# Four peeled trips in the pair loops, the general path's node update moved onto the same helper, the zero fill of its sums counted on the scatter semaphore, and a capped path flag

A Trainium2 kernel in raw Bass, reviewed for correctness before it was run.

## The reference

~~~python
import numpy as np
import jax
import jax.numpy as jnp
def _softmax(x, axis=-1):
    return jax.nn.softmax(x, axis=axis)
def _gelu(x):
    return jax.nn.gelu(x, approximate=True)
def _silu(x):
    return jax.nn.silu(x)
def _sigmoid(x):
    return jax.nn.sigmoid(x)
def _layernorm(x, axis=-1, eps=1e-05):
    m = jnp.mean(x, axis=axis, keepdims=True)
    v = jnp.var(x, axis=axis, keepdims=True)
    return (x - m) / jnp.sqrt(v + eps)
def _scatter_add(tgt, idx, src, axis=0):
    return tgt.at[idx].add(src)
def _segment_sum(src, seg, n):
    return jax.ops.segment_sum(src, seg, n)
kernel_name = 'mk_gnn_preln_d1_gnn_r8_5211be'
def setup_inputs(seed: int=0):
    np.random.seed(seed)
    _w = jnp.asarray
    def _rec_inputs():
        import jax
        import jax.numpy as jnp
        _gk = jax.random.key(seed)
        x = -0.000202 + 1 * jax.random.normal(jax.random.fold_in(_gk, 1), (12500, 64), jnp.float32)
        src = jax.random.randint(jax.random.fold_in(_gk, 2), (400000,), 0, 12500, jnp.int32)
        dst = jax.random.randint(jax.random.fold_in(_gk, 3), (400000,), 0, 12500, jnp.int32)
        _o = jnp.argsort(dst, stable=True)
        src = src[_o]
        dst = dst[_o]
        edge_weight1 = 9.9816e-05 + 0.999782 * jax.random.normal(jax.random.fold_in(_gk, 12), (400000, 1), jnp.float32)
        return (x, src, dst, edge_weight1)
    x, src, dst, edge_weight1 = _rec_inputs()
    def _L0_gnn_setup():
        import jax, jax.numpy as jnp
        import numpy as np
        N = 12500
        E = 156250
        H = 64
        T = 2
        def _gru_cell(inp, h, Wih, bih, Whh, bhh):
            gi = inp @ Wih.T + bih
            gh = h @ Whh.T + bhh
            i_r, i_z, i_n = jnp.split(gi, 3, axis=1)
            h_r, h_z, h_n = jnp.split(gh, 3, axis=1)
            r = jax.nn.sigmoid(i_r + h_r)
            z = jax.nn.sigmoid(i_z + h_z)
            n = jnp.tanh(i_n + r * h_n)
            return (1.0 - z) * n + z * h
        key = jax.random.key(seed)
        ks = jax.random.split(key, 10)
        s = 0.1
        return {'x': jax.random.normal(ks[0], (N, H), dtype=jnp.float32), 'edge_index': jax.random.randint(ks[1], (2, E), 0, N, dtype=jnp.int64), 'edge_attr': jax.random.normal(ks[2], (E, 1), dtype=jnp.float32), 'msg_W': jax.random.normal(ks[3], (T, H, 2 * H + 1), dtype=jnp.float32) * s, 'msg_b': jax.random.normal(ks[4], (T, H), dtype=jnp.float32) * s, 'gru_Wih': jax.random.normal(ks[5], (T, 3 * H, H), dtype=jnp.float32) * s, 'gru_bih': jax.random.normal(ks[6], (T, 3 * H), dtype=jnp.float32) * s, 'gru_Whh': jax.random.normal(ks[7], (T, 3 * H, H), dtype=jnp.float32) * s, 'gru_bhh': jax.random.normal(ks[8], (T, 3 * H), dtype=jnp.float32) * s}
    _L0_gnn_all = _L0_gnn_setup()
    _L0_gnn_in = {k: v for k, v in _L0_gnn_all.items() if k in ('msg_W', 'msg_b', 'gru_Wih', 'gru_bih', 'gru_Whh', 'gru_bhh')}
    del _L0_gnn_all
    return {'x': x, 'src': src, 'dst': dst, 'edge_weight1': edge_weight1, 'L0_gnn_msg_W': _L0_gnn_in['msg_W'], 'L0_gnn_msg_b': _L0_gnn_in['msg_b'], 'L0_gnn_gru_Wih': _L0_gnn_in['gru_Wih'], 'L0_gnn_gru_bih': _L0_gnn_in['gru_bih'], 'L0_gnn_gru_Whh': _L0_gnn_in['gru_Whh'], 'L0_gnn_gru_bhh': _L0_gnn_in['gru_bhh']}
def reference(x, src, dst, edge_weight1, L0_gnn_msg_W, L0_gnn_msg_b, L0_gnn_gru_Wih, L0_gnn_gru_bih, L0_gnn_gru_Whh, L0_gnn_gru_bhh):
    import jax
    import jax.numpy as jnp
    def _L0_gnn_ref(x, edge_index, edge_attr, msg_W, msg_b, gru_Wih, gru_bih, gru_Whh, gru_bhh):
        import jax, jax.numpy as jnp
        import numpy as np
        N = 12500
        E = 156250
        H = 64
        T = 2
        def _gru_cell(inp, h, Wih, bih, Whh, bhh):
            gi = inp @ Wih.T + bih
            gh = h @ Whh.T + bhh
            i_r, i_z, i_n = jnp.split(gi, 3, axis=1)
            h_r, h_z, h_n = jnp.split(gh, 3, axis=1)
            r = jax.nn.sigmoid(i_r + h_r)
            z = jax.nn.sigmoid(i_z + h_z)
            n = jnp.tanh(i_n + r * h_n)
            return (1.0 - z) * n + z * h
        row, col = (edge_index[0], edge_index[1])
        num_rounds = msg_W.shape[0]
        for t in range(num_rounds):
            src = x[row]
            dest = x[col]
            m_input = jnp.concatenate([dest, src, edge_attr], axis=1)
            messages = m_input @ msg_W[t].T + msg_b[t]
            agg = jax.ops.segment_sum(messages, row, num_segments=x.shape[0])
            x = _gru_cell(agg, x, gru_Wih[t], gru_bih[t], gru_Whh[t], gru_bhh[t])
        return x
    edge_index = jnp.stack([src, dst])
    h = jnp.maximum(_layernorm(x, axis=-1), 0.0)
    x = x + _L0_gnn_ref(h, edge_index, edge_weight1, L0_gnn_msg_W, L0_gnn_msg_b, L0_gnn_gru_Wih, L0_gnn_gru_bih, L0_gnn_gru_Whh, L0_gnn_gru_bhh)
    return x
_drawn_inputs = setup_inputs
def setup_inputs(seed=0):
    import zlib
    import numpy as np
    out = dict(_drawn_inputs(seed))
    spreads = {}
    factors = {}
    for name, (base, spread) in spreads.items():
        noise = np.random.default_rng([zlib.crc32(name.encode()), seed]).standard_normal(out[name].shape)
        drawn = base * np.exp(spread * noise) if base else spread * noise
        out[name] = jnp.asarray(drawn.astype(out[name].dtype))
    for name, factor in factors.items():
        out[name] = (out[name] * factor).astype(out[name].dtype)
    return out
~~~

## The kernel before

This version passed the check below.

Parts that the change does not touch are left out, as marked.

~~~python
from contextlib import ExitStack
import concourse.bass as bass
from concourse import mybir
P = 128
F32 = mybir.dt.float32
F16 = mybir.dt.float16
BF16 = mybir.dt.bfloat16
I32 = mybir.dt.int32
ALU = mybir.AluOpType
ACT = mybir.ActivationFunctionType
AX = mybir.AxisListType
EPS = 1e-5
SLOTS = 64
BIG = 2048.0
LO = 2048.0
UJ = 4
NQ = 4
TENSOR_PATH, GENERAL_PATH = 0, 1
LAG = 2
class Chain:
    def __init__(self, engine, sem):
        self.engine, self.sem, self.at = engine, sem, 0
    def __call__(self, ins):
        self.at += 1
        ins.then_inc(self.sem, 1)
        self.engine.wait_ge(self.sem, self.at)
def wait(engine, sem, value):
    if not isinstance(value, int) or value > 0:
        engine.wait_ge(sem, value)
def past(i, n):
    return not isinstance(i, int) or i >= n
def in_pairs(engine, n, body):
    body(0, 0, 0)
    body(1, 1, 0)
    if n // 2 > 1:
        with engine.Fori(1, n // 2) as i:
            body(2 * i, 0, i)
            body(2 * i + 1, 1, i)
    if n % 2:
        body(n - 1, 0, n // 2)
def tiles_per_chunk(tiles, nodes, node_tiles):
    edges = tiles * P
    fits = [k for k in range(1, tiles + 1)
            if tiles % k == 0 and k * P * nodes <= 0.8 * P * edges and k * P <= 0.52 * SLOTS * node_tiles]
    return max(fits)
def split(t, a):
    return t.rearrange("p (a b) -> p a b", a=a)
def along(t, n):
    return t.rearrange("p (a o) -> p a o", o=1).broadcast_to([t.shape[0], t.shape[1], n])
def across(t, n):
    return t.rearrange("p (o b) -> p o b", o=1).broadcast_to([t.shape[0], n, t.shape[1]])
def build(nc, x, src, dst, attr, msg_W, msg_b, Wih, bih, Whh, bhh, out):
    N, H = x.shape
    E = src.shape[0]
    ROUNDS = msg_W.shape[0]
    NT = -(-N // P)
    NP = NT * P
    TAIL = N - (NT - 1) * P
    ET = E // P
    CT = tiles_per_chunk(ET, N, NT)
    C = ET // CT
    GT = max(k for k in range(1, CT + 1) if CT % k == 0 and k * NT <= 512)
    NG = CT // GT
    J = -(-C // 2)
    NU = -(-J // UJ)
    UQ = -(-NU // NQ)
    QC = UQ * UJ * 2
    assert E % P == 0 and H == 64 and NT % 2 == 0 and NU > (NQ - 1) * UQ and UQ >= LAG and N >= P
    HA = H + 2
    G = 3 * H
    SKIP = float(1 << 22)
    def pairs_of(u):
        return range(u * UJ, min(u * UJ + UJ, J))
    SUM_AT, TURN_AT, GATES_AT, SIGMOID_AT, TANH_AT = [min(k, NU - 2) for k in (3, 7, 11, 15, 1)]
    def units_of(q):
        return range(q * UQ, min(q * UQ + UQ, NU))
    with ExitStack() as ctx:
# ... lines 78 to 81 left out
        def sb(name, shape, dt=F32, scope=ctx):
            return scope.enter_context(nc.sbuf_tensor(unused(name), shape, dt))
        def ps(name, shape, dt=F32, scope=ctx):
            return scope.enter_context(nc.psum_tensor(unused(name), shape, dt))
        def sem(name):
            return ctx.enter_context(nc.semaphore(name))
        def dram(name, shape, dt=F32):
            return nc.dram_tensor(name, shape, dt, kind="Internal").ap()
# ... lines 90 to 104 left out
        def plain(ins):
            return ins.wait_op(begun, 1, "sem-ge")
        ones = sb("ones", [P, P])
        zeros = sb("zeros", [P, HA])
# ... lines 109 to 131 left out
        N_CONST, N_INPUTS, N_BIASES = 9, 16 * (4 + 2 * ROUNDS), 16 * 3 * ROUNDS
# ... lines 133 to 143 left out
        with nc.Block() as block:
            @block.sync
            def _(sp):
                with nc.allow_non_contiguous_dma(reason="small weights"):
# ... lines 148 to 158 left out
                    for r in range(ROUNDS):
                        sp.dma_start(w_node[HA - 1:HA, r, 0:G], bih[r:r + 1, :]).then_inc(biases, 16)
                        sp.dma_start(bias[HA - 1:HA, r, 0:2 * H], bhh[r:r + 1, 0:2 * H]).then_inc(biases, 16)
                        sp.dma_start(bias[HA - 1:HA, r, 3 * H:4 * H], bhh[r:r + 1, 2 * H:G]).then_inc(biases, 16)
# ... lines 163 to 344 left out
        with nc.Block() as block:
            @block.tensor
            def _(te):
                te.wait_ge(mats, 3)
                def place(c, b):
                    te.wait_ge(code_ready, c + 1)
                    te.wait_ge(attr_ready, c + 1)
                    te.wait_ge(onehot32_ready, c + 1)
                    wait(te, slots_kept, 2 * (c - 1))
                    for t in range(CT):
                        last = nc.tensor.matmul(ps_slots[b][:], placed_vals[b][:, t, :, :].rearrange("p v s -> p (v s)"),
                                                onehot32[b][:, t, :], start=(t == 0), stop=(t == CT - 1))
                    last.then_inc(slots_ps, 1)
                def body(c, b, half):
                    te.wait_ge(onehot_ready, c + 1)
                    wait(te, before_ready, c - 1)
                    for t in range(CT):
                        last = nc.tensor.matmul(ps_before[b], before16[:], onehot[b][:, t, :],
# ... lines 363 to 365 left out
                    for g in range(NG):
                        wait(te, top_ready, c * NG + g - 1)
                        n = (c * NG + g) % 2 if isinstance(c, int) else (b * NG + g) % 2
                        nc.tensor.matmul(ps_count[n], unit16[:], across(lanes_before[b][:], GT), start=True, stop=False)
                        nc.tensor.matmul(ps_count[n], lift[:], onehot[b][:, g * GT:(g + 1) * GT, :], start=False,
                                         stop=True).then_inc(count_ps, 1)
                    if past(c, 1):
                        place(c - 1, 1 - b)
                in_pairs(te, C, body)
                place(C - 1, (C - 1) % 2)
            @block.scalar
            def _(act):
                def keep(c, b, half):
                    act.wait_ge(slots_ps, c + 1)
                    lanes = slice(b * SLOTS, b * SLOTS + SLOTS)
                    plain(nc.scalar.activation(at_slot[lanes, bass.ds(half, 1), :].rearrange("p o s -> p (o s)"),
                                               ps_slots[b][0:SLOTS, :], ACT.Copy)).then_inc(slots_kept, 1)
                    plain(nc.scalar.activation(attr_slot[lanes, bass.ds(half, 1), :].rearrange("p o s -> p (o s)"),
                                               ps_slots[b][SLOTS:2 * SLOTS, :], ACT.Copy)).then_inc(slots_kept, 1)
                def body(c, b, half):
                    act.wait_ge(before_ps, c + 1)
                    wait(act, count_ps, (c - 1) * NG)
                    nc.scalar.activation(lanes_before[b][:], ps_before[b], ACT.Copy).then_inc(before_ready, 1)
                    wait(act, slots_ps, c - 1)
                    nc.scalar.activation(onehot32[b][:], onehot[b][:], ACT.Copy).then_inc(onehot32_ready, 1)
                    if past(c, 1):
                        keep(c - 1, 1 - b, half - 1 + b)
                in_pairs(act, C, body)
                keep(C - 1, (C - 1) % 2, (C - 1) // 2)
            @block.gpsimd
            def _(pool):
                def body(c, b, half):
                    pool.wait_ge(slot_ready, c + 1)
                    wait(pool, slots_ps, c - 1)
                    plain(nc.gpsimd.tensor_tensor(placed_vals[b][:, :, 1, :], slot1[b][:],
                                                  along(attr_e[:, bass.ds(c, 1), :].rearrange("p o t -> p (o t)"), SLOTS),
                                                  ALU.mult)).then_inc(attr_ready, 1)
                in_pairs(pool, C, body)
            @block.vector
            def _(dve):
                nc.vector.tensor_scalar(lift[:], ident[:], BIG, None, ALU.mult).then_inc(mats, 1)
                nc.vector.tensor_copy(unit16[:], ident[:]).then_inc(mats, 1)
                nc.vector.tensor_copy(before16[:], later[:]).then_inc(mats, 1)
                def hot(c, b):
                    wait(dve, count_ps, (c - 1) * NG)
                    wait(dve, onehot32_ready, c - 1)
                    nc.vector.tensor_tensor(onehot[b][:], across(iota[:, 0:NT], CT),
                                            along(tile_e[:, bass.ds(c, 1), :].rearrange("p o t -> p (o t)"), NT),
                                            ALU.is_equal).then_inc(onehot_ready, 1)
                def place(c, b):
                    wait(dve, attr_ready, c - 1)
                    nc.vector.tensor_tensor(slot1[b][:], across(iota[:, 0:SLOTS], CT), along(rank[b][:], SLOTS),
                                            ALU.is_equal).then_inc(slot_ready, 1)
                    dve.wait_ge(slot_ready, c + 1)
                    wait(dve, slots_ps, c - 1)
                    nc.vector.tensor_tensor(placed_vals[b][:, :, 0, :], slot1[b][:],
                                            along(code[:, bass.ds(c, 1), :].rearrange("p o t -> p (o t)"), SLOTS),
                                            ALU.mult).then_inc(code_ready, 1)
                def body(c, b, half):
                    hot(c, b)
                    if past(c, 1):
# ... lines 427 to 432 left out
                    dve.wait_ge(top_ready, (c + 1) * NG)
                    wait(dve, slot_ready, c - 1)
                    nc.vector.scalar_tensor_tensor(out=rank[b][:], in0=top[b][:], scalar=-BIG,
                                                   in1=twins[:, bass.ds(c, 1), :].rearrange("p o t -> p (o t)"),
                                                   op0=ALU.add, op1=ALU.add).then_inc(rank_ready, 1)
                    dve.wait_ge(rank_ready, c + 1)
                    wait(dve, worst_ready, c)
                    nc.vector.tensor_tensor(worst[:], worst[:], rank[b][:], ALU.max).then_inc(worst_ready, 1)
                in_pairs(dve, C, body)
# ... lines 442 to 452 left out
        with nc.Block() as block:
            @block.tensor
            def _(te):
                te.wait_ge(check_ready, 1)
                nc.tensor.transpose(ps_check[0:3, 0:P], check[:], ident[:]).then_inc(check_ps, 1)
                te.wait_ge(over_ready, 1)
                nc.tensor.matmul(ps_check[0:1, P:P + 1], over[:, 3:4], ones[0:3, 0:1], start=True, stop=True).then_inc(over_ps, 1)
            @block.vector
            def _(dve):
                step = Chain(dve, dve_check)
                step(nc.vector.tensor_reduce(check[:, 0:1], worst[:], AX.X, ALU.max))
                step(nc.vector.tensor_scalar(check[:, 0:1], check[:, 0:1], float(SLOTS - 1), None, ALU.subtract))
                step(nc.vector.tensor_scalar(check[:, 1:2], stray[:, 0:1], float(P - 1), None, ALU.subtract))
                nc.vector.tensor_scalar(check[:, 2:3], stray[:, 1:2], -1.0, None, ALU.mult).then_inc(check_ready, 1)
                dve.wait_ge(check_ps, 1)
                step(nc.vector.tensor_reduce(over[:, 2:3], ps_check[0:3, 0:P], AX.X, ALU.max))
                nc.vector.tensor_scalar(over[:, 3:4], over[:, 2:3], 0.0, None, ALU.is_gt).then_inc(over_ready, 1)
                dve.wait_ge(over_ps, 1)
                step(nc.vector.tensor_copy(misfit[:], ps_check[0:1, P:P + 1]))
        loop_scope.close()
        slot_i = sb("slot_i", [P, J, NT], I32, scope=slot_scope)
        dst_lane = sb("dst_lane", [P, J, NT], scope=slot_scope)
        lanes_T = [sb(f"lanes_T{b}", [NT, UJ * P], F16, scope=slot_scope) for b in pair]
        ps_lanes = [ps(f"ps_lanes{b}", [P, UJ * P], scope=slot_scope) for b in pair]
        unpacked = sem("unpacked")
        lanes_ps = sem("lanes_ps")
        lanes_ready = sem("lanes_ready")
        lanes_out = [sem(f"lanes_out{b}") for b in pair]
        dve_unpack = sem("dve_unpack")
        lane_i = at_slot[:].bitcast(I32)
        with nc.Block() as block:
            @block.vector
            def _(dve):
                step = Chain(dve, dve_unpack)
                step(nc.vector.tensor_scalar(at_slot[:], at_slot[:], -1.0, None, ALU.add))
                step(nc.vector.tensor_copy(slot_i[:], at_slot[:]))
                step(nc.vector.tensor_scalar(lane_i, slot_i[:], P - 1, None, ALU.bitwise_and))
# ... lines 490 to 493 left out
            def _(te):
                te.wait_ge(unpacked, 1)
                for u in range(NU):
                    wait(te, lanes_ready, u - 1)
                    for k, j in enumerate(pairs_of(u)):
                        last = nc.tensor.transpose(ps_lanes[u % 2][0:NT, k * P:(k + 1) * P], dst_lane[:, j, :], ident[:])
                    last.then_inc(lanes_ps, 1)
            @block.scalar
            def _(act):
                for u in range(NU):
                    act.wait_ge(lanes_ps, u + 1)
                    wait(act, lanes_out[u % 2], 16 * (u // 2))
                    n = len(pairs_of(u)) * P
                    nc.scalar.activation(lanes_T[u % 2][:, 0:n], ps_lanes[u % 2][0:NT, 0:n], ACT.Copy).then_inc(lanes_ready, 1)
            @block.sync
            def _(sp):
# ... lines 510 to 513 left out
                for b in pair:
                    wait(sp, lanes_out[b], 16 * ((NU + 1 - b) // 2))
        slot_scope.close()
        def only(bind, path):
            def bound(program):
                @bind
                def _(engine):
                    taken = engine.value_load(misfit[0:1, 0:1], min_val=0, max_val=1)
                    with engine.If(taken < 1 if path == TENSOR_PATH else taken > 0):
                        program(engine)
            return bound
        def windows_round(r, scope, rows_of):
# ... lines 526 to 532 left out
            with nc.Block() as block:
                @only(block.vector, TENSOR_PATH)
                def _(dve):
                    step = Chain(dve, dve_parts)
                    step(nc.vector.tensor_copy(parts[:, :, 0:H], h[:, :, 0:H]))
                    step(nc.vector.tensor_tensor(rest[:], h[:, :, 0:H], parts[:, :, 0:H], ALU.subtract))
                    nc.vector.tensor_scalar(parts[:, :, H:2 * H], rest[:], LO, None, ALU.mult).then_inc(parts_made, 1)
                @only(block.sync, TENSOR_PATH)
                def _(sp):
# ... lines 542 to 545 left out
                    with sp.Fori(0, C) as c:
                        at = sp.value_load(first[0:1, bass.ds(c, 1)], min_val=0, max_val=NP - P)
                        sp.dma_start(rows_of[:, bass.ds(c, 1), :].rearrange("p o f -> p (o f)"),
                                     parts_dram[bass.ds(at, P), :]).then_inc(windows_in, 16)
                    sp.wait_ge(windows_in, 16 * C)
            parts_scope.close()
        def sums_round(r, scope):
# ... lines 553 to 576 left out
            with nc.Block() as block:
                @only(block.sync, TENSOR_PATH)
                def _(sp):
                    def body(s, b, half):
                        for q in range(NQ):
                            wait(sp, dst1_ready, (s - 1) * NQ + q + 1)
                            n = min((q + 1) * QC, 2 * J) - q * QC
                            sp.dma_start(lanes[q][:, 0:n * SLOTS],
                                         lanes_dram[bass.ds(s, 1), q * QC * SLOTS:(q * QC + n) * SLOTS]
                                         .broadcast_to([P, n * SLOTS])).then_inc(lanes_in[q], 16)
                    in_pairs(sp, NT, body)
                @only(block.gpsimd, TENSOR_PATH)
                def _(pool):
                    if r:
                        return
                    def body(s, b, half):
                        own = lambda n: pool.wait_ge(pool_own, 5 * s + n)
                        wait(pool, scattered, (s - 1) * NU)
# ... lines 595 to 726 left out
                def _(dve):
                    def one_hots(s, q):
                        n = min((q + 1) * QC, 2 * J) - q * QC
                        dve.wait_ge(lanes_in[q], 16 * s + 16)
                        wait(dve, gathered, done_with(s, q))
                        nc.vector.tensor_scalar(dst1[q % 2][:, 0:n * SLOTS], lanes[q][:, 0:n * SLOTS], lane_no[:, 0:1], None,
                                                ALU.is_equal).then_inc(dst1_ready, 1)
                        wait(dve, scattered, done_with(s, q))
                        nc.vector.tensor_tensor(src1[q % 2][:, 0:n // 2, :], across(iota[:], n // 2),
                                                along(src_lane[:, q * QC // 2:q * QC // 2 + n // 2, bass.ds(s, 1)]
                                                      .rearrange("p j o -> p (j o)"), P),
                                                ALU.is_equal).then_inc(src1_ready, 1)
                    def current(k, b):
                        if r == 0:
                            dve.wait_ge(sums4_ready, k + 1)
                            plain(nc.vector.tensor_reduce(h[:, bass.ds(k, 1), H:H + 1],
                                                          sums4[b][:, 0:3].rearrange("p (o f) -> p o f", o=1),
                                                          AX.X, ALU.add)).then_inc(attr_sum, 1)
                            plain(nc.vector.tensor_copy(degree[:, bass.ds(k, 1)], sums4[b][:, 3:4])).then_inc(attr_sum, 1)
                            dve.wait_ge(attr_sum, 2 * k + 2)
                        wait(dve, turned, k - 1)
                        plain(nc.vector.tensor_copy(hcur[b][:].rearrange("p (o f) -> p o f", o=1),
                                                    h[:, bass.ds(k, 1), :])).then_inc(cur_ready, 1)
                    def gate_inputs(k, b):
                        dve.wait_ge(gates_ready, k + 1)
                        nc.vector.tensor_copy(gi[b][:], ps_gates[:, 0:G]).then_inc(gi_half, 1)
                        dve.wait_ge(gi_half, k + 1)
                        nc.vector.scalar_tensor_tensor(out=gi[b][:], in0=ps_gates[:, 4 * H:4 * H + G],
                                                       scalar=degree[:, bass.ds(k, 1)], in1=gi[b][:],
                                                       op0=ALU.mult, op1=ALU.add).then_inc(gi_ready, 1)
                    def tanh_inputs(k, b):
                        dve.wait_ge(rz_ready, k + 1)
                        nc.vector.tensor_tensor(tn[b][:], rz[b][:, 0:H], ps_gates[:, G:4 * H], ALU.mult).then_inc(tn_half, 1)
                        dve.wait_ge(tn_half, k + 1)
                        nc.vector.tensor_tensor(tn[b][:], tn[b][:], gi[b][:, 2 * H:G], ALU.add).then_inc(tn_ready, 1)
                    def mix(k, b):
                        dve.wait_ge(cand_ready, k + 1)
                        nc.vector.tensor_tensor(tn[b][:], hcur[b][:, 0:H], cand[b][:], ALU.subtract).then_inc(mixed, 1)
                        dve.wait_ge(mixed, 2 * k + 1)
                        nc.vector.tensor_tensor(tn[b][:], tn[b][:], rz[b][:, H:2 * H], ALU.mult).then_inc(mixed, 1)
                        dve.wait_ge(mixed, 2 * k + 2)
                        nc.vector.tensor_tensor(h[:, bass.ds(k, 1), 0:H], tn[b][:].rearrange("p (o f) -> p o f", o=1),
                                                cand[b][:].rearrange("p (o f) -> p o f", o=1), ALU.add).then_inc(h_new, 1)
                    nc.vector.memset(nothing[:], 0.0)
                    for k in range(4):
                        ins = nc.vector.memset(rows[k][:], 0.0)
                    ins.then_inc(rows_zero, 1)
                    def body(s, b, half):
                        one_hots(s, 0)
                        if past(s, 2):
# ... lines 777 to 793 left out
                    mix(NT - 1, b)
                    dve.wait_ge(h_new, NT)
        def general_round(r, scope):
            src_sb = sb("src_sb", [P, ET], I32, scope=scope)
# ... lines 798 to 819 left out
            h_got = sem(f"h_got{r}")
            before_got = sem(f"before_got{r}")
            srcT_ready = sem(f"srcT_ready{r}")
            put_ready = sem(f"put_ready{r}")
            group_sum = sem(f"group_sum{r}")
            after_ready = sem(f"after_ready{r}")
            put_done = sem(f"put_done{r}")
            dve_edge = sem(f"dve_edge{r}")
            N_OWN = 6
            with nc.Block() as block:
                @only(block.sync, GENERAL_PATH)
                def _(sp):
                    with nc.allow_non_contiguous_dma(reason="rows of nodes"):
                        sp.dma_start(src_sb[:], src.rearrange("(p t) -> p t", p=P)).then_inc(edges_in, 16)
                        sp.dma_start(dst_sb[:], dst.rearrange("(p t) -> p t", p=P)).then_inc(edges_in, 16)
                        sp.dma_start(attr_sb[:], attr.rearrange("(p t) o -> p (t o)", p=P)).then_inc(edges_in, 16)
                        sp.dma_start(h_dram.rearrange("(t p) f -> p t f", p=P), h[:, :, 0:H]).then_inc(stored, 16)
                        sp.dma_start(sums_dram.rearrange("(t p) f -> p t f", p=P),
                                     zeros[:].rearrange("p (o f) -> p o f", o=1).broadcast_to([P, NT, HA])).then_inc(stored, 16)
                    sp.wait_ge(stored, 32)
                @only(block.gpsimd, GENERAL_PATH)
                def _(pool):
                    pool.wait_ge(stored, 32)
                    last_node = pool.to_reg(N - 1)
                    with pool.Fori(0, ET) as i:
                        pool.wait_ge(now_ready, 3 * i + 3)
                        nc.gpsimd.indirect_dma_start(
                            out=payload[:, 0:H], out_offset=None, in_=h_dram,
                            in_offset=bass.IndirectOffsetOnAxis(ap=dst_now[:], axis=0)).wait_op(stored, 32, 'sem-ge').then_inc(h_got, 16)
                        pool.wait_ge(put_done, 16 * i)
                        nc.gpsimd.indirect_dma_start(
                            out=before[:], out_offset=None, in_=sums_dram,
                            in_offset=bass.IndirectOffsetOnAxis(ap=src_now[:], axis=0)).wait_op(stored, 32, 'sem-ge').then_inc(before_got, 16)
                        pool.wait_ge(put_ready, i + 1)
                        pool.wait_ge(after_ready, i + 1)
                        nc.gpsimd.indirect_dma_start(
                            out=sums_dram, out_offset=bass.IndirectOffsetOnAxis(ap=put_at[:], axis=0),
                            in_=after[:], in_offset=None, bounds_check=last_node, oob_is_err=False).wait_op(stored, 32, 'sem-ge').then_inc(put_done, 16)
                    pool.wait_ge(put_done, 16 * ET)
                @only(block.tensor, GENERAL_PATH)
                def _(te):
                    with te.Fori(0, ET) as i:
                        te.wait_ge(now_ready, 3 * i + 3)
                        nc.tensor.transpose(ps_a[:, 0:P], srcf[:].broadcast_to([P, P]), ident[:]).then_inc(srcT_ready, 1)
                        te.wait_ge(put_ready, i + 1)
                        te.wait_ge(h_got, 16 * i + 16)
                        nc.tensor.matmul(ps_b[:, 0:HA], same[:], payload[:], start=True, stop=True).then_inc(group_sum, 1)
                @only(block.vector, GENERAL_PATH)
                def _(dve):
                    dve.wait_ge(edges_in, 48)
                    nc.vector.memset(payload[:, HA - 1:HA], 1.0)
                    with dve.Fori(0, ET) as i:
                        dve.wait_ge(put_done, 16 * i)
                        nc.vector.tensor_copy(dst_now[:], dst_sb[:, bass.ds(i, 1)]).then_inc(now_ready, 1)
                        nc.vector.tensor_copy(src_now[:], src_sb[:, bass.ds(i, 1)])
                        nc.vector.tensor_copy(payload[:, H:H + 1], attr_sb[:, bass.ds(i, 1)]).then_inc(now_ready, 1)
                        nc.vector.tensor_copy(srcf[:], src_sb[:, bass.ds(i, 1)]).then_inc(now_ready, 1)
                        dve.wait_ge(now_ready, 3 * i + 3)
                        dve.wait_ge(srcT_ready, i + 1)
                        nc.vector.tensor_scalar(same[:], ps_a[:, 0:P], srcf[:, 0:1], None, ALU.is_equal).then_inc(dve_edge, 1)
                        dve.wait_ge(dve_edge, N_OWN * i + 1)
                        nc.vector.tensor_tensor(dup[:], same[:], earlier[:], ALU.mult).then_inc(dve_edge, 1)
                        dve.wait_ge(dve_edge, N_OWN * i + 2)
                        nc.vector.tensor_reduce(ndup[:], dup[:], AX.X, ALU.add).then_inc(dve_edge, 1)
                        dve.wait_ge(dve_edge, N_OWN * i + 3)
                        nc.vector.tensor_scalar(ndup[:], ndup[:], 1.0, SKIP, ALU.min, ALU.mult).then_inc(dve_edge, 1)
                        dve.wait_ge(dve_edge, N_OWN * i + 4)
                        nc.vector.tensor_tensor(putf[:], ndup[:], srcf[:], ALU.add).then_inc(dve_edge, 1)
                        dve.wait_ge(dve_edge, N_OWN * i + 5)
                        nc.vector.tensor_copy(put_at[:], putf[:]).then_inc(put_ready, 1)
                        dve.wait_ge(group_sum, i + 1)
                        dve.wait_ge(before_got, 16 * i + 16)
                        nc.vector.tensor_tensor(after[:], before[:], ps_b[:, 0:HA], ALU.add).then_inc(after_ready, 1)
                        nc.vector.tensor_copy(ndup[:], ndup[:]).then_inc(dve_edge, 1)
            sums_got = [sem(f"sums_got{r}_{b}") for b in range(2)]
            cur_ready = sem(f"cur_ready{r}")
            T_turned = sem(f"T_turned{r}")
            T_ready = sem(f"T_ready{r}")
            gates_ready = sem(f"gates_ready{r}")
            gi_ready = sem(f"gi_ready{r}")
            rz_ready = sem(f"rz_ready{r}")
            tn_ready = sem(f"tn_ready{r}")
            cand_ready = sem(f"cand_ready{r}")
            h_new = sem(f"h_new{r}")
            dve_gru = sem(f"dve_gru{r}")
            with nc.Block() as block:
                @only(block.sync, GENERAL_PATH)
                def _(sp):
                    with sp.Fori(0, NT // 2) as i:
                        for b in range(2):
                            sp.wait_ge(h_new, 2 * i)
                            sp.dma_start(sums[b][:], sums_dram[bass.ds((2 * i + b) * P, P), :]).then_inc(sums_got[b], 16)
                @only(block.tensor, GENERAL_PATH)
                def _(te):
                    with te.Fori(0, NT // 2) as i:
                        for b in range(2):
                            k = 2 * i + b
                            te.wait_ge(cur_ready, k + 1)
                            te.wait_ge(T_ready, 2 * k)
                            nc.tensor.transpose(ps_T[0:HA, P:2 * P], hcur[b][:], ident[:])
                            nc.tensor.transpose(ps_T[0:H, 0:P], sums[b][:, 0:H], ident[:]).then_inc(T_turned, 1)
                            te.wait_ge(T_ready, 2 * k + 2)
                            te.wait_ge(h_new, 2 * i)
                            nc.tensor.matmul(ps_gates[b][:, 0:4 * H + G], hT[b][:], w_node[:, r, :], start=True, stop=False)
                            nc.tensor.matmul(ps_gates[b][:, 0:G], sumT[b][0:H, :], w_sum[0:H, r, :], start=False,
                                             stop=True).then_inc(gates_ready, 1)
                @only(block.scalar, GENERAL_PATH)
                def _(act):
                    with act.Fori(0, NT // 2) as i:
                        for b in range(2):
                            k = 2 * i + b
                            act.wait_ge(T_turned, k + 1)
                            act.wait_ge(gates_ready, 2 * i)
                            nc.scalar.activation(sumT[b][0:H, :], ps_T[0:H, 0:P], ACT.Copy).then_inc(T_ready, 1)
                            nc.scalar.activation(hT[b][:], ps_T[0:HA, P:2 * P], ACT.Copy).then_inc(T_ready, 1)
                            act.wait_ge(gi_ready, k + 1)
                            nc.scalar.activation(rz[b][:], gi[b][:, 0:2 * H], ACT.Sigmoid).then_inc(rz_ready, 1)
                            act.wait_ge(tn_ready, k + 1)
                            nc.scalar.activation(cand[b][:], tn[b][:], ACT.Tanh).then_inc(cand_ready, 1)
                @only(block.vector, GENERAL_PATH)
                def _(dve):
                    with dve.Fori(0, NT // 2) as i:
                        for b in range(2):
                            k = 2 * i + b
                            own = lambda n: 5 * k + n
                            dve.wait_ge(sums_got[b], 16 * i + 16)
                            nc.vector.tensor_copy(h[:, bass.ds(k, 1), H:H + 1],
                                                  sums[b][:, H:H + 1].rearrange("p (o f) -> p o f", o=1)).then_inc(dve_gru, 1)
                            dve.wait_ge(dve_gru, own(1))
                            nc.vector.tensor_copy(hcur[b][:].rearrange("p (o f) -> p o f", o=1),
                                                  h[:, bass.ds(k, 1), :]).then_inc(cur_ready, 1)
                            dve.wait_ge(gates_ready, k + 1)
                            nc.vector.tensor_copy(gi[b][:], ps_gates[b][:, 0:G]).then_inc(dve_gru, 1)
                            dve.wait_ge(dve_gru, own(2))
                            nc.vector.scalar_tensor_tensor(out=gi[b][:], in0=ps_gates[b][:, 4 * H:4 * H + G],
                                                           scalar=sums[b][:, H + 1:HA], in1=gi[b][:],
                                                           op0=ALU.mult, op1=ALU.add).then_inc(gi_ready, 1)
                            dve.wait_ge(gi_ready, k + 1)
                            dve.wait_ge(rz_ready, k + 1)
                            nc.vector.tensor_tensor(tn[b][:], rz[b][:, 0:H], ps_gates[b][:, G:4 * H], ALU.mult).then_inc(dve_gru, 1)
                            dve.wait_ge(dve_gru, own(3))
                            nc.vector.tensor_tensor(tn[b][:], tn[b][:], gi[b][:, 2 * H:G], ALU.add).then_inc(tn_ready, 1)
                            dve.wait_ge(cand_ready, k + 1)
                            dve.wait_ge(cur_ready, k + 1)
                            nc.vector.tensor_tensor(tn[b][:], hcur[b][:, 0:H], cand[b][:], ALU.subtract).then_inc(dve_gru, 1)
                            dve.wait_ge(dve_gru, own(4))
                            nc.vector.tensor_tensor(tn[b][:], tn[b][:], rz[b][:, H:2 * H], ALU.mult).then_inc(dve_gru, 1)
                            dve.wait_ge(dve_gru, own(5))
                            nc.vector.tensor_tensor(h[:, bass.ds(k, 1), 0:H], tn[b][:].rearrange("p (o f) -> p o f", o=1),
                                                    cand[b][:].rearrange("p (o f) -> p o f", o=1), ALU.add).then_inc(h_new, 1)
        for r in range(ROUNDS):
            with ExitStack() as scope:
                sums_round(r, scope)
        for r in range(ROUNDS):
            with ExitStack() as scope:
                general_round(r, scope)
        x_again = sem("x_again")
        added = sem("added")
        result = sem("result")
        wide = sb("wide_again", [P, NT, H])
        with nc.Block() as block:
            @block.sync
            def _(sp):
                with nc.allow_non_contiguous_dma(reason="rows of nodes"):
                    sp.dma_start(wide[:, 0:NT - 1, :], x[0:(NT - 1) * P, :].rearrange("(t p) f -> p t f", p=P)).then_inc(x_again, 16)
                    sp.dma_start(wide[0:TAIL, NT - 1, :], x[(NT - 1) * P:N, :]).then_inc(x_again, 16)
                    sp.wait_ge(added, 2)
                    sp.dma_start(out[0:(NT - 1) * P, :].rearrange("(t p) f -> p t f", p=P), wide[:, 0:NT - 1, :]).then_inc(result, 16)
# ... lines 988 to 990 left out
            def _(dve):
                dve.wait_ge(x_again, 32)
                nc.vector.tensor_tensor(wide[:, 0:NT - 1, :], wide[:, 0:NT - 1, :], h[:, 0:NT - 1, 0:H], ALU.add).then_inc(added, 1)
                nc.vector.tensor_tensor(wide[0:TAIL, NT - 1, :], wide[0:TAIL, NT - 1, :], h[0:TAIL, NT - 1, 0:H],
                                        ALU.add).then_inc(added, 1)
_INS = ["x", "src", "dst", "edge_weight1", "L0_gnn_msg_W", "L0_gnn_msg_b", "L0_gnn_gru_Wih", "L0_gnn_gru_bih",
        "L0_gnn_gru_Whh", "L0_gnn_gru_bhh"]
def kernel(**inputs):
# ... lines 999 to 1004 left out
    for name in _INS:
        a = _np.ascontiguousarray(inputs[name])
        arrays[f"in_{name}_dram"] = a
        args.append(nc.dram_tensor(f"in_{name}_dram", a.shape, _mybir.dt.from_np(a.dtype), kind="ExternalInput").ap())
    out = nc.dram_tensor("out_0_dram", inputs["x"].shape, F32, kind="ExternalOutput").ap()
# ... lines 1010 to 1013 left out
~~~

## The change

The change keeps register-valued semaphore waits away from zero. `in_pairs` now unrolls its first `PEELED` trips with Python integers, so small wait values are dropped at build time, and the general path's node update uses that helper in place of its own loops. In the edge loop the zero fill of `sums_dram` counts as the first 16 of `put_done`, so every trip waits for `16 * i + 16`. The path flag `misfit` is capped at 1, so it stays inside the range that `value_load` declares.

~~~diff
--- before.py
+++ after.py
@@ -15,8 +15,9 @@
 LO = 2048.0
 UJ = 4
 NQ = 4
 TENSOR_PATH, GENERAL_PATH = 0, 1
+PEELED = 4
 LAG = 2
 class Chain:
     def __init__(self, engine, sem):
         self.engine, self.sem, self.at = engine, sem, 0
@@ -29,15 +30,15 @@
         engine.wait_ge(sem, value)
 def past(i, n):
     return not isinstance(i, int) or i >= n
 def in_pairs(engine, n, body):
-    body(0, 0, 0)
-    body(1, 1, 0)
-    if n // 2 > 1:
-        with engine.Fori(1, n // 2) as i:
+    for i in range(min(PEELED, n)):
+        body(i, i % 2, i // 2)
+    if n // 2 > PEELED // 2:
+        with engine.Fori(PEELED // 2, n // 2) as i:
             body(2 * i, 0, i)
             body(2 * i + 1, 1, i)
-    if n % 2:
+    if n % 2 and n > PEELED:
         body(n - 1, 0, n // 2)
 def tiles_per_chunk(tiles, nodes, node_tiles):
     edges = tiles * P
     fits = [k for k in range(1, tiles + 1)
@@ -467,9 +468,9 @@
                 dve.wait_ge(check_ps, 1)
                 step(nc.vector.tensor_reduce(over[:, 2:3], ps_check[0:3, 0:P], AX.X, ALU.max))
                 nc.vector.tensor_scalar(over[:, 3:4], over[:, 2:3], 0.0, None, ALU.is_gt).then_inc(over_ready, 1)
                 dve.wait_ge(over_ps, 1)
-                step(nc.vector.tensor_copy(misfit[:], ps_check[0:1, P:P + 1]))
+                step(nc.vector.tensor_scalar(misfit[:], ps_check[0:1, P:P + 1], 1.0, None, ALU.min))
         loop_scope.close()
         slot_i = sb("slot_i", [P, J, NT], I32, scope=slot_scope)
         dst_lane = sb("dst_lane", [P, J, NT], scope=slot_scope)
         lanes_T = [sb(f"lanes_T{b}", [NT, UJ * P], F16, scope=slot_scope) for b in pair]
@@ -834,29 +835,30 @@
                         sp.dma_start(dst_sb[:], dst.rearrange("(p t) -> p t", p=P)).then_inc(edges_in, 16)
                         sp.dma_start(attr_sb[:], attr.rearrange("(p t) o -> p (t o)", p=P)).then_inc(edges_in, 16)
                         sp.dma_start(h_dram.rearrange("(t p) f -> p t f", p=P), h[:, :, 0:H]).then_inc(stored, 16)
                         sp.dma_start(sums_dram.rearrange("(t p) f -> p t f", p=P),
-                                     zeros[:].rearrange("p (o f) -> p o f", o=1).broadcast_to([P, NT, HA])).then_inc(stored, 16)
-                    sp.wait_ge(stored, 32)
+                                     zeros[:].rearrange("p (o f) -> p o f", o=1).broadcast_to([P, NT, HA])).then_inc(put_done, 16)
+                    sp.wait_ge(stored, 16)
+                    sp.wait_ge(put_done, 16)
                 @only(block.gpsimd, GENERAL_PATH)
                 def _(pool):
-                    pool.wait_ge(stored, 32)
+                    pool.wait_ge(stored, 16)
                     last_node = pool.to_reg(N - 1)
                     with pool.Fori(0, ET) as i:
                         pool.wait_ge(now_ready, 3 * i + 3)
                         nc.gpsimd.indirect_dma_start(
                             out=payload[:, 0:H], out_offset=None, in_=h_dram,
-                            in_offset=bass.IndirectOffsetOnAxis(ap=dst_now[:], axis=0)).wait_op(stored, 32, 'sem-ge').then_inc(h_got, 16)
-                        pool.wait_ge(put_done, 16 * i)
+                            in_offset=bass.IndirectOffsetOnAxis(ap=dst_now[:], axis=0)).wait_op(stored, 16, 'sem-ge').then_inc(h_got, 16)
+                        pool.wait_ge(put_done, 16 * i + 16)
                         nc.gpsimd.indirect_dma_start(
                             out=before[:], out_offset=None, in_=sums_dram,
-                            in_offset=bass.IndirectOffsetOnAxis(ap=src_now[:], axis=0)).wait_op(stored, 32, 'sem-ge').then_inc(before_got, 16)
+                            in_offset=bass.IndirectOffsetOnAxis(ap=src_now[:], axis=0)).wait_op(stored, 16, 'sem-ge').then_inc(before_got, 16)
                         pool.wait_ge(put_ready, i + 1)
                         pool.wait_ge(after_ready, i + 1)
                         nc.gpsimd.indirect_dma_start(
                             out=sums_dram, out_offset=bass.IndirectOffsetOnAxis(ap=put_at[:], axis=0),
-                            in_=after[:], in_offset=None, bounds_check=last_node, oob_is_err=False).wait_op(stored, 32, 'sem-ge').then_inc(put_done, 16)
-                    pool.wait_ge(put_done, 16 * ET)
+                            in_=after[:], in_offset=None, bounds_check=last_node, oob_is_err=False).wait_op(stored, 16, 'sem-ge').then_inc(put_done, 16)
+                    pool.wait_ge(put_done, 16 * ET + 16)
                 @only(block.tensor, GENERAL_PATH)
                 def _(te):
                     with te.Fori(0, ET) as i:
                         te.wait_ge(now_ready, 3 * i + 3)
@@ -868,9 +870,9 @@
                 def _(dve):
                     dve.wait_ge(edges_in, 48)
                     nc.vector.memset(payload[:, HA - 1:HA], 1.0)
                     with dve.Fori(0, ET) as i:
-                        dve.wait_ge(put_done, 16 * i)
+                        dve.wait_ge(put_done, 16 * i + 16)
                         nc.vector.tensor_copy(dst_now[:], dst_sb[:, bass.ds(i, 1)]).then_inc(now_ready, 1)
                         nc.vector.tensor_copy(src_now[:], src_sb[:, bass.ds(i, 1)])
                         nc.vector.tensor_copy(payload[:, H:H + 1], attr_sb[:, bass.ds(i, 1)]).then_inc(now_ready, 1)
                         nc.vector.tensor_copy(srcf[:], src_sb[:, bass.ds(i, 1)]).then_inc(now_ready, 1)
@@ -904,70 +906,67 @@
             dve_gru = sem(f"dve_gru{r}")
             with nc.Block() as block:
                 @only(block.sync, GENERAL_PATH)
                 def _(sp):
-                    with sp.Fori(0, NT // 2) as i:
-                        for b in range(2):
-                            sp.wait_ge(h_new, 2 * i)
-                            sp.dma_start(sums[b][:], sums_dram[bass.ds((2 * i + b) * P, P), :]).then_inc(sums_got[b], 16)
+                    def body(k, b, half):
+                        wait(sp, h_new, 2 * half)
+                        sp.dma_start(sums[b][:], sums_dram[bass.ds(k * P, P), :]).then_inc(sums_got[b], 16)
+                    in_pairs(sp, NT, body)
                 @only(block.tensor, GENERAL_PATH)
                 def _(te):
-                    with te.Fori(0, NT // 2) as i:
-                        for b in range(2):
-                            k = 2 * i + b
-                            te.wait_ge(cur_ready, k + 1)
-                            te.wait_ge(T_ready, 2 * k)
-                            nc.tensor.transpose(ps_T[0:HA, P:2 * P], hcur[b][:], ident[:])
-                            nc.tensor.transpose(ps_T[0:H, 0:P], sums[b][:, 0:H], ident[:]).then_inc(T_turned, 1)
-                            te.wait_ge(T_ready, 2 * k + 2)
-                            te.wait_ge(h_new, 2 * i)
-                            nc.tensor.matmul(ps_gates[b][:, 0:4 * H + G], hT[b][:], w_node[:, r, :], start=True, stop=False)
-                            nc.tensor.matmul(ps_gates[b][:, 0:G], sumT[b][0:H, :], w_sum[0:H, r, :], start=False,
-                                             stop=True).then_inc(gates_ready, 1)
+                    def body(k, b, half):
+                        te.wait_ge(cur_ready, k + 1)
+                        wait(te, T_ready, 2 * k)
+                        nc.tensor.transpose(ps_T[0:HA, P:2 * P], hcur[b][:], ident[:])
+                        nc.tensor.transpose(ps_T[0:H, 0:P], sums[b][:, 0:H], ident[:]).then_inc(T_turned, 1)
+                        te.wait_ge(T_ready, 2 * k + 2)
+                        wait(te, h_new, 2 * half)
+                        nc.tensor.matmul(ps_gates[b][:, 0:4 * H + G], hT[b][:], w_node[:, r, :], start=True, stop=False)
+                        nc.tensor.matmul(ps_gates[b][:, 0:G], sumT[b][0:H, :], w_sum[0:H, r, :], start=False,
+                                         stop=True).then_inc(gates_ready, 1)
+                    in_pairs(te, NT, body)
                 @only(block.scalar, GENERAL_PATH)
                 def _(act):
-                    with act.Fori(0, NT // 2) as i:
-                        for b in range(2):
-                            k = 2 * i + b
-                            act.wait_ge(T_turned, k + 1)
-                            act.wait_ge(gates_ready, 2 * i)
-                            nc.scalar.activation(sumT[b][0:H, :], ps_T[0:H, 0:P], ACT.Copy).then_inc(T_ready, 1)
-                            nc.scalar.activation(hT[b][:], ps_T[0:HA, P:2 * P], ACT.Copy).then_inc(T_ready, 1)
-                            act.wait_ge(gi_ready, k + 1)
-                            nc.scalar.activation(rz[b][:], gi[b][:, 0:2 * H], ACT.Sigmoid).then_inc(rz_ready, 1)
-                            act.wait_ge(tn_ready, k + 1)
-                            nc.scalar.activation(cand[b][:], tn[b][:], ACT.Tanh).then_inc(cand_ready, 1)
+                    def body(k, b, half):
+                        act.wait_ge(T_turned, k + 1)
+                        wait(act, gates_ready, 2 * half)
+                        nc.scalar.activation(sumT[b][0:H, :], ps_T[0:H, 0:P], ACT.Copy).then_inc(T_ready, 1)
+                        nc.scalar.activation(hT[b][:], ps_T[0:HA, P:2 * P], ACT.Copy).then_inc(T_ready, 1)
+                        act.wait_ge(gi_ready, k + 1)
+                        nc.scalar.activation(rz[b][:], gi[b][:, 0:2 * H], ACT.Sigmoid).then_inc(rz_ready, 1)
+                        act.wait_ge(tn_ready, k + 1)
+                        nc.scalar.activation(cand[b][:], tn[b][:], ACT.Tanh).then_inc(cand_ready, 1)
+                    in_pairs(act, NT, body)
                 @only(block.vector, GENERAL_PATH)
                 def _(dve):
-                    with dve.Fori(0, NT // 2) as i:
-                        for b in range(2):
-                            k = 2 * i + b
-                            own = lambda n: 5 * k + n
-                            dve.wait_ge(sums_got[b], 16 * i + 16)
-                            nc.vector.tensor_copy(h[:, bass.ds(k, 1), H:H + 1],
-                                                  sums[b][:, H:H + 1].rearrange("p (o f) -> p o f", o=1)).then_inc(dve_gru, 1)
-                            dve.wait_ge(dve_gru, own(1))
-                            nc.vector.tensor_copy(hcur[b][:].rearrange("p (o f) -> p o f", o=1),
-                                                  h[:, bass.ds(k, 1), :]).then_inc(cur_ready, 1)
-                            dve.wait_ge(gates_ready, k + 1)
-                            nc.vector.tensor_copy(gi[b][:], ps_gates[b][:, 0:G]).then_inc(dve_gru, 1)
-                            dve.wait_ge(dve_gru, own(2))
-                            nc.vector.scalar_tensor_tensor(out=gi[b][:], in0=ps_gates[b][:, 4 * H:4 * H + G],
-                                                           scalar=sums[b][:, H + 1:HA], in1=gi[b][:],
-                                                           op0=ALU.mult, op1=ALU.add).then_inc(gi_ready, 1)
-                            dve.wait_ge(gi_ready, k + 1)
-                            dve.wait_ge(rz_ready, k + 1)
-                            nc.vector.tensor_tensor(tn[b][:], rz[b][:, 0:H], ps_gates[b][:, G:4 * H], ALU.mult).then_inc(dve_gru, 1)
-                            dve.wait_ge(dve_gru, own(3))
-                            nc.vector.tensor_tensor(tn[b][:], tn[b][:], gi[b][:, 2 * H:G], ALU.add).then_inc(tn_ready, 1)
-                            dve.wait_ge(cand_ready, k + 1)
-                            dve.wait_ge(cur_ready, k + 1)
-                            nc.vector.tensor_tensor(tn[b][:], hcur[b][:, 0:H], cand[b][:], ALU.subtract).then_inc(dve_gru, 1)
-                            dve.wait_ge(dve_gru, own(4))
-                            nc.vector.tensor_tensor(tn[b][:], tn[b][:], rz[b][:, H:2 * H], ALU.mult).then_inc(dve_gru, 1)
-                            dve.wait_ge(dve_gru, own(5))
-                            nc.vector.tensor_tensor(h[:, bass.ds(k, 1), 0:H], tn[b][:].rearrange("p (o f) -> p o f", o=1),
-                                                    cand[b][:].rearrange("p (o f) -> p o f", o=1), ALU.add).then_inc(h_new, 1)
+                    def body(k, b, half):
+                        own = lambda n: 5 * k + n
+                        dve.wait_ge(sums_got[b], 16 * half + 16)
+                        nc.vector.tensor_copy(h[:, bass.ds(k, 1), H:H + 1],
+                                              sums[b][:, H:H + 1].rearrange("p (o f) -> p o f", o=1)).then_inc(dve_gru, 1)
+                        dve.wait_ge(dve_gru, own(1))
+                        nc.vector.tensor_copy(hcur[b][:].rearrange("p (o f) -> p o f", o=1),
+                                              h[:, bass.ds(k, 1), :]).then_inc(cur_ready, 1)
+                        dve.wait_ge(gates_ready, k + 1)
+                        nc.vector.tensor_copy(gi[b][:], ps_gates[b][:, 0:G]).then_inc(dve_gru, 1)
+                        dve.wait_ge(dve_gru, own(2))
+                        nc.vector.scalar_tensor_tensor(out=gi[b][:], in0=ps_gates[b][:, 4 * H:4 * H + G],
+                                                       scalar=sums[b][:, H + 1:HA], in1=gi[b][:],
+                                                       op0=ALU.mult, op1=ALU.add).then_inc(gi_ready, 1)
+                        dve.wait_ge(gi_ready, k + 1)
+                        dve.wait_ge(rz_ready, k + 1)
+                        nc.vector.tensor_tensor(tn[b][:], rz[b][:, 0:H], ps_gates[b][:, G:4 * H], ALU.mult).then_inc(dve_gru, 1)
+                        dve.wait_ge(dve_gru, own(3))
+                        nc.vector.tensor_tensor(tn[b][:], tn[b][:], gi[b][:, 2 * H:G], ALU.add).then_inc(tn_ready, 1)
+                        dve.wait_ge(cand_ready, k + 1)
+                        dve.wait_ge(cur_ready, k + 1)
+                        nc.vector.tensor_tensor(tn[b][:], hcur[b][:, 0:H], cand[b][:], ALU.subtract).then_inc(dve_gru, 1)
+                        dve.wait_ge(dve_gru, own(4))
+                        nc.vector.tensor_tensor(tn[b][:], tn[b][:], rz[b][:, H:2 * H], ALU.mult).then_inc(dve_gru, 1)
+                        dve.wait_ge(dve_gru, own(5))
+                        nc.vector.tensor_tensor(h[:, bass.ds(k, 1), 0:H], tn[b][:].rearrange("p (o f) -> p o f", o=1),
+                                                cand[b][:].rearrange("p (o f) -> p o f", o=1), ALU.add).then_inc(h_new, 1)
+                    in_pairs(dve, NT, body)
         for r in range(ROUNDS):
             with ExitStack() as scope:
                 sums_round(r, scope)
         for r in range(ROUNDS):
~~~

## The check

The check is the build for the chip, then a run in the instruction-level simulator with its race detector on. The run must end, and the outputs must be finite and agree with the reference within bounds. The ways it can end:

A. it passes
B. a data race: two accesses to the same memory (SBUF, PSUM or DRAM) that nothing orders, a PSUM bank conflict among them
C. a semaphore race: a wait that different increments can meet, or an increment or clear that is not ordered with a wait and can change what the wait sees
D. deadlock or hang: instructions wait on each other for ever, whether the build finds the cycle, the simulator stops, or the run times out
E. NaN or inf turns up in an output or on the way
F. wrong values: finite, but they differ from the reference by more than the check allows
G. a read of memory that was never written or still holds another tile's data, or an access out of bounds
H. the build refuses the kernel: no space, an operand or instruction that the hardware rules do not allow, or a check of the builder such as low-precision accumulation
I. the chip stops the program with an error

## The review, before the run

**Trip coverage.** With N = 12500 and E = 400000, NT = 98 and ET = 3125. `tiles_per_chunk` gives CT = 25, so C = 125, NG = 5, J = 63 and NU = 16.
- For n = 125, `in_pairs` runs 0..3, then `Fori(2, 62)` gives 4..123, and the tail runs `body(124, 0, 62)`.
- For n = 98 it runs 0..3, then `Fori(2, 49)` gives 4..97, with no tail.
- No trip is missed or repeated.

**Trips 2 and 3 as integers.** They get `i % 2` and `i // 2`, the same b and half that the loop passed.
- `ps_count` parity: for c = 3 the integer form is (15 + g) % 2 and the register form is (5 + g) % 2, which agree. For c = 2 both are g % 2.
- `keep(c - 1, 1 - b, half - 1 + b)` gives keep(1, 1, 0) and keep(2, 0, 1), as required.
- `past(c, 1)` and `past(s, 2)` are true at 2 and 3, as they were for a register.
- `place(c - 1, 1 - b)` at c = 2 waits for `slots_kept` at 2 * (1 - 1) = 0. `wait` now drops it, where the register wait was met at once. No ordering is lost.
- `bass.ds` with an integer was already used in trips 0, 1 and 124.

**`put_done` (edge loop).** This place deserves the least trust, because one semaphore now takes increments from an SP DMA and from Pool scatters.
- The zero fill adds 16. Scatter i is issued only after Pool passes `pool.wait_ge(put_done, 16 * i + 16)`, so scatter 0 cannot contribute to the first 16.
- Only one DMA on this semaphore is in flight at a time. After scatter i the count is 16 * i + 32, which is the wait of trip i + 1.
- The total is 16 + 16 * 3125 = 50016, matching `16 * ET + 16`.
- SP's `sp.wait_ge(put_done, 16)` needs its own fill whatever Pool adds later.
- The read of `sums_dram` into `before` sits behind the new wait, so it cannot pass the fill. The scatter follows that read through `after_ready`.
- DVE's wait before it rewrites `dst_now` and `src_now` moved by the same 16.

**`stored`.** Only the `h_dram` store remains on it, so it reaches 16. Pool's standalone wait, the `wait_op` calls and SP's wait all ask for 16.

**Node update on `in_pairs`.** The bodies keep their instructions and their order.
- `own(n)` is still 5 * k + n, and each body makes five `dve_gru` increments.
- `sums_got[b]` is waited at 16 * half + 16, one DMA per parity per half.
- `T_ready` gets two increments per k, waited at 2 * k and 2 * k + 2.
- `h_new` at 2 * half holds back reuse of `sums[b]` and `ps_gates[b]`. `gates_ready` at 2 * half holds back `sumT[b]` and `hT[b]`.
- At half = 0 the dropped waits are zero waits. Every engine uses the same trip order, so no cycle appears.

**`misfit`.** `tensor_scalar(misfit[:], ps_check[0:1, P:P + 1], 1.0, None, ALU.min)` reads one PSUM operand. VectorE computes in fp32 and converts on output, so counts 0..3 become 0 or 1. It stays inside the same `Chain` step, so the increment count is unchanged.

**Path taken.** About 32.7 edges fall in each (chunk, node tile) bin, with a deviation near 5.7. Over 12250 bins the maximum stays below 64. A chunk covers about 100 nodes against a window of 128. The flag should therefore be 0 and the tensor path should run, where only the peeling and the cap differ. The general path must still build.

**Space and numerics.** No tile, bank or semaphore is added. Code grows by a few bodies per engine. Arithmetic on the tensor path is unchanged.

**Left open.** The elided bodies cannot be read, so one that treats an integer 2 or 3 specially cannot be excluded. A builder rule against two DMA issuers on one semaphore is also possible, though no page states one.

Chances: A 0.89, B 0.02, C 0.025, D 0.015, E 0.005, F 0.01, G 0.005, H 0.025, I 0.005.

Forecast: A

## The result

The version passed the check.

## Which parts matter

Each of these was run through the same check:

- the change without its part at lines 848 to 852 (from `in_offset=bass.IndirectOffsetOnAxis(ap=dst_now[:], axis=0)).wait_op(st`) of the kernel before: passed the check
- the change without its part at lines 857 to 858 (from `in_=after[:], in_offset=None, bounds_check=last_node, oob_is_err=False`) of the kernel before: passed the check
- the change without its part at lines 872 to 969 (from `dve.wait_ge(put_done, 16 * i)`) of the kernel before: passed the check

## Why

**Which path the check ran.** The three reduced runs settle this. With lines 848 to 852 left as before, both gathers keep `.wait_op(stored, 32, 'sem-ge')`. The changed SP program now adds to `stored` only once, with the 16 of the `h_dram` store. In the printed code nothing else raises it, so the first gather of trip 0 could never start. That run still passed.

With lines 857 to 858 left as before, the scatter would wait for the same unreachable 32, and that passed too. With lines 872 to 969 left as before, DVE's `dve.wait_ge(put_done, 16 * i)` is one DMA short of the new base. DVE could then rewrite `put_at` while the previous scatter still reads it. That passed as well.

Together these runs say that the blocks under `GENERAL_PATH` are built but not entered on this data. The `only` guard skips them, since `misfit` is 0. The counts agree: about 33 edges per bin against 64 slots, and about 100 nodes per chunk against a window of 128.

**What did run: `in_pairs`.** This helper drives the packing block and loops of the tensor path. For n = 125, integers cover trips 0 to 3, `engine.Fori(PEELED // 2, n // 2)` covers 4 to 123, and the tail covers 124. For n = 98, the loop covers 4 to 97 and there is no tail.

Each trip keeps its old `b` and `half`. The `ps_count` parity for c = 3 is (15 + g) % 2 as an integer and (5 + g) % 2 as a register, which agree. Integer values of zero or less are dropped by `wait`, and such a wait orders nothing. Waits for buffer reuse stay. For example, `wait(pool, slots_ps, c - 1)` is still a real wait for 1 at trip 2.

Small slips would have broken it:
- Keeping the loop start at 1 would run trips 2 and 3 twice and push the semaphores that those bodies raise ahead of their waits.
- An odd `PEELED` of 3 would repeat trip 2.
- Passing half 0 to trip 2 would give `keep(1, 1, -1)`, a negative slot row.

None of these was run.

**`misfit`.** `ps_check[0:1, P:P + 1]` holds the sum of up to three flags, and `value_load` declares `max_val=1`. Here the sum is 0, so `ALU.min` with 1.0 changes nothing. The instruction stays in the same `step(...)`, so the chain count holds. The cap matters only for a sum of 2 or 3 (not run).

**General path, by reading only (not run).**
- The zero fill adds the first 16 to `put_done`. Pool reaches scatter 0 only after `pool.wait_ge(put_done, 16 * i + 16)`, so a scatter cannot stand in for the fill.
- After scatter i the count is 16 * i + 32, which is what trip i + 1 asks. The end is 16 * 3125 + 16 = 50016.
- `stored` is 16 at its increment and at all of its waits.
- In the node update, `dve_gru` gets five increments per k, `T_ready` two, and `sums_got[b]` 16 per half. These equal their waits.

**Not settled.** The pass says nothing about the general path at run time, either in its new form or in the old one. No run separates the peeling or the cap from the rest, and no run shows that either was needed. The bodies left out of the listing were exercised where the tensor path uses them, but they cannot be traced here.

## On a chip

A chip run on the same data should skip the general path too, so its `put_done` scheme, fed by one SP DMA and then by Pool scatters, would still be untried there. The Trainium skill's "DMA: Bandwidth & Descriptors" warns that two DMAs in flight on one semaphore can fill each other's count. By the code only one is in flight at a time, because each scatter follows a full wait.

## The review in hindsight

The forecast was right. The deciding step was counting `in_pairs` trips for 125 and 98 and showing that trips 2 and 3 keep their `b`, `half` and bank parity. The other was working out that the flag "should therefore be 0 and the tensor path should run". The reduced runs bear that out: versions whose gathers or scatter wait for an unreachable `stored` of 32 passed.

One flaw is real. The review named `put_done` as "least trust" and spent its longest section there, while its own later estimate put that semaphore in code the check does not enter. At run time this check could fault the peeled helper, which the printed programs of the packing block share, and the cap. The `put_done` counts match their waits by reading, but they could not influence a run that skips them. The review did draw that line under "Path taken", yet it left its "least trust" where it was.

## What to carry to other kernels

When a kernel chooses between paths at run time, work out from the input sizes which path the check enters before weighing its semaphores. Here variants with an unreachable wait in the other path passed, so a pass is no evidence for a skipped path beyond that it builds. When loop trips are peeled, count the trips for each n in use and compare every argument of the peeled trips with what the loop would have passed. When one semaphore collects several DMAs and a wait asks for less than their total, show that each DMA that the wait does not count is issued only after the counted ones are complete.
